# A change to a kernel

A Trainium2 kernel in Tile. Each change is traced through the code before it is run; then its result is given, and at the end why.

## The reference

~~~python
import numpy as np
import jax
import jax.numpy as jnp
def _softmax(x, axis=-1):
    return jax.nn.softmax(x, axis=axis)
def _gelu(x):
    return jax.nn.gelu(x, approximate=True)
def _silu(x):
    return jax.nn.silu(x)
def _sigmoid(x):
    return jax.nn.sigmoid(x)
def _layernorm(x, axis=-1, eps=1e-5):
    m = jnp.mean(x, axis=axis, keepdims=True)
    v = jnp.var(x, axis=axis, keepdims=True)
    return (x - m) / jnp.sqrt(v + eps)
def _scatter_add(tgt, idx, src, axis=0):
    return tgt.at[idx].add(src)
def _segment_sum(src, seg, n):
    return jax.ops.segment_sum(src, seg, n)
kernel_name = 'mk_adj_preln_d2_adj_512_089c84'
def setup_inputs(seed: int = 0):
    np.random.seed(seed)
    _w = jnp.asarray
    def _rec_inputs():
        import jax
        import jax.numpy as jnp
        _gk = jax.random.key(seed)
        x = -0.0005207 + 1.001 * jax.random.normal(jax.random.fold_in(_gk, 1), (4096, 512), jnp.float32)
        _w = (1.0 + jnp.arange(4096, dtype=jnp.float32)) ** -0.5
        _w = _w / _w.mean()
        _pij = jnp.clip(0.00195312 * _w[:, None] * _w[None, :], 0.0, 1.0)
        _a = jax.random.uniform(jax.random.fold_in(_gk, 2), (4096, 4096)) < _pij
        _a = jnp.logical_or(_a, jnp.swapaxes(_a, -1, -2))
        _a = jnp.logical_or(_a, jnp.eye(4096, dtype=bool))
        _af = _a.astype(jnp.float32)
        _af = _af * jax.random.uniform(jax.random.fold_in(_gk, 3), (4096, 4096), jnp.float32, 0.05, 5.41998)
        adj = _af
        return x, adj
    x, adj = _rec_inputs()
    def _L0_gnn_setup():
        import jax, jax.numpy as jnp
        import numpy as np
        N = 4096
        DIM_IN = 512
        DIM_Q = 512
        DIM_K = 512
        N_GRAPHS = 32
        key = jax.random.key(seed)
        ks = jax.random.split(key, 9)
        x = jax.random.normal(ks[0], (N, DIM_IN), dtype=jnp.float32)
        b = jax.random.normal(ks[1], (N, N), dtype=jnp.float32)
        edge_encoding = jax.random.normal(ks[2], (N, N), dtype=jnp.float32)
        ptr = jnp.arange(N_GRAPHS + 1, dtype=jnp.int64) * (N // N_GRAPHS)
        s_in = 1.0 / np.sqrt(DIM_IN)
        Wq = jax.random.normal(ks[3], (DIM_Q, DIM_IN), dtype=jnp.float32) * s_in
        bq = jnp.zeros((DIM_Q,), dtype=jnp.float32)
        Wk = jax.random.normal(ks[4], (DIM_K, DIM_IN), dtype=jnp.float32) * s_in
        bk = jnp.zeros((DIM_K,), dtype=jnp.float32)
        Wv = jax.random.normal(ks[5], (DIM_K, DIM_IN), dtype=jnp.float32) * s_in
        bv = jnp.zeros((DIM_K,), dtype=jnp.float32)
        return {'x': x, 'b': b, 'edge_encoding': edge_encoding, 'ptr': ptr, 'Wq': Wq, 'bq': bq, 'Wk': Wk, 'bk': bk, 'Wv': Wv, 'bv': bv}
    _L0_gnn_all = _L0_gnn_setup()
    _L0_gnn_in = {k: v for k, v in _L0_gnn_all.items() if k in ('ptr', 'Wq', 'bq', 'Wk', 'bk', 'Wv', 'bv', )}
    del _L0_gnn_all
    def _L1_gnn_setup():
        import jax, jax.numpy as jnp
        import numpy as np
        N = 4096
        IN = 512
        H = 8
        D = 64
        EDGE_PROB = 0.01
        key = jax.random.key(seed)
        kx, ka, kw, ko, kd = jax.random.split(key, 5)
        x = jax.random.normal(kx, (N, IN), dtype=jnp.float32)
        adj = (jax.random.uniform(ka, (N, N)) < EDGE_PROB).astype(jnp.float32)
        adj = jnp.maximum(adj, jnp.eye(N, dtype=jnp.float32))
        W = jax.random.normal(kw, (H, IN, D), dtype=jnp.float32) * (1.0 / np.sqrt(IN))
        a_origin = jax.random.normal(ko, (H, D), dtype=jnp.float32) * 0.1
        a_dst = jax.random.normal(kd, (H, D), dtype=jnp.float32) * 0.1
        return {'x': x, 'adj': adj, 'W': W, 'a_origin': a_origin, 'a_dst': a_dst}
    _L1_gnn_all = _L1_gnn_setup()
    _L1_gnn_in = {k: v for k, v in _L1_gnn_all.items() if k in ('W', 'a_origin', 'a_dst', )}
    del _L1_gnn_all
    return {
        "x": x,
        "adj": adj,
        "L0_gnn_ptr": _L0_gnn_in["ptr"],
        "L0_gnn_Wq": _L0_gnn_in["Wq"],
        "L0_gnn_bq": _L0_gnn_in["bq"],
        "L0_gnn_Wk": _L0_gnn_in["Wk"],
        "L0_gnn_bk": _L0_gnn_in["bk"],
        "L0_gnn_Wv": _L0_gnn_in["Wv"],
        "L0_gnn_bv": _L0_gnn_in["bv"],
        "L1_gnn_W": _L1_gnn_in["W"],
        "L1_gnn_a_origin": _L1_gnn_in["a_origin"],
        "L1_gnn_a_dst": _L1_gnn_in["a_dst"],
    }
def reference(x, adj, L0_gnn_ptr, L0_gnn_Wq, L0_gnn_bq, L0_gnn_Wk, L0_gnn_bk, L0_gnn_Wv, L0_gnn_bv, L1_gnn_W, L1_gnn_a_origin, L1_gnn_a_dst):
    import jax
    import jax.numpy as jnp
    def _L0_gnn_ref(x, b, edge_encoding, ptr, Wq, bq, Wk, bk, Wv, bv):
        import jax, jax.numpy as jnp
        import numpy as np
        N = 4096
        DIM_IN = 512
        DIM_Q = 512
        DIM_K = 512
        N_GRAPHS = 32
        n = x.shape[0]
        graph_id = jnp.searchsorted(ptr, jnp.arange(n), side='right') - 1
        mask = graph_id[:, None] == graph_id[None, :]
        query = x @ Wq.T + bq
        key = x @ Wk.T + bk
        value = x @ Wv.T + bv
        scale = 1.0 / jnp.sqrt(jnp.float32(query.shape[-1]))
        a = jnp.where(mask, query @ key.T * scale, 0.0)
        scores = (a + b + edge_encoding) * jnp.where(mask, 1.0, -1000000.0)
        softmax = jax.nn.softmax(scores, axis=-1) * mask
        return softmax @ value
    def _L1_gnn_ref(x, adj, W, a_origin, a_dst):
        import jax, jax.numpy as jnp
        import numpy as np
        N = 4096
        IN = 512
        H = 8
        D = 64
        EDGE_PROB = 0.01
        mx = jnp.einsum('nf,hfd->hnd', x, W)
        s_i = jnp.einsum('hnd,hd->hn', mx, a_origin)
        t_j = jnp.einsum('hnd,hd->hn', mx, a_dst)
        logits = s_i[:, :, None] + t_j[:, None, :]
        neg_inf = jnp.finfo(logits.dtype).min
        masked = jnp.where(adj[None] > 0, logits, neg_inf)
        attn = jax.nn.softmax(masked, axis=-1)
        out_h = jnp.einsum('hij,hjd->hid', attn, mx)
        return jnp.transpose(out_h, (1, 0, 2)).reshape(N, H * D)
    h = jnp.maximum(_layernorm(x, axis=-1), 0.0)
    x = x + _L0_gnn_ref(h, adj, adj, L0_gnn_ptr, L0_gnn_Wq, L0_gnn_bq, L0_gnn_Wk, L0_gnn_bk, L0_gnn_Wv, L0_gnn_bv)
    h = jnp.maximum(_layernorm(x, axis=-1), 0.0)
    x = x + _L1_gnn_ref(h, adj, L1_gnn_W, L1_gnn_a_origin, L1_gnn_a_dst)
    return x
~~~

## The kernel

This version passes the check below. Parts that the changes do not touch are left out, as marked.

~~~python
from contextlib import ExitStack
import concourse.bass as bass
import concourse.tile as tile
from concourse import mybir
from concourse.bass import ds, ts
from concourse.masks import make_identity
from concourse._compat import with_exitstack
F32 = mybir.dt.float32
F32R = mybir.dt.float32r
BF16 = mybir.dt.bfloat16
FP8 = mybir.dt.float8e4
I32 = mybir.dt.int32
AF = mybir.ActivationFunctionType
ALU = mybir.AluOpType
AX = mybir.AxisListType
PSUM = bass.MemoryType.PSUM
DRAM = bass.MemoryType.DRAM
P = 128
N = 4096
D = 512
NT = N // P
KC = D // P
H = 8
HD = D // H
NH = N // 2
G = 2
BY = 4
B = 32
NW = NT // BY
HW = D // 2
WX = D + H
ES = D
EC = ES + H
CB = 3
CW1 = 174
EW = CB * CW1
NEG = -1.0e6
EPS = 1e-5
SCALE = float(D) ** -0.5
BIG_T = 40.0
AB = 7
MIXED = NT // 2
AHEAD = 8
LO = 8
E_MIN, E_MAX = 4.3e-18, 2.3e17
S_MIN, S_MAX = 1e-15, 1e30
ACCEPT = 1.5e-18
# ... lines 48 to 63 left out
):
    nc = tc.nc
    NPTR = ptr.shape[1]
    const = ctx.enter_context(tc.tile_pool(name="const", bufs=1))
    dram = ctx.enter_context(tc.tile_pool(name="dram", bufs=1, space=DRAM))
    small = ctx.enter_context(tc.tile_pool(name="small", bufs=4))
    a_d = dram.tile([NT, P, N // BY], F32, name="a_d")
    hT_d = dram.tile([NW, P, P // B, KC * P], F32, name="hT_d")
    x1_d = dram.tile([NT, P, D], F32, name="x1_d")
    ident = const.tile([P, P], F32, name="ident")
    make_identity(nc, ident)
    one = const.tile([P, 1], F32, name="one")
    nc.gpsimd.memset(one, 1.0)
    neghalf = const.tile([P, 1], F32, name="neghalf")
    nc.gpsimd.memset(neghalf, -0.5)
    bq_sb = const.tile([P, KC], F32, name="bq_sb")
    nc.scalar.dma_start(bq_sb, bq)
    bk_sb = const.tile([P, KC], F32, name="bk_sb")
    nc.scalar.dma_start(bk_sb, bk)
    bv_sb = const.tile([P, D], F32, name="bv_sb")
    rs_all = const.tile([P, NT], F32, name="rs_all")
    e_all = const.tile([P, NT, H], F32, name="e_all")
    den_all = const.tile([P, NT], F32, name="den_all")
    held = const.tile([P, 7], F32, name="held")
    bad_i = const.tile([1, 1], I32, name="bad_i")
    def load_adj(pool, k):
        a = pool.tile([P, NH], F32, name="a")
        nc.sync.dma_start(a, adj[ts(k // 2, P), ts(k % 2, NH)])
        return a
    def moments(src):
        stats = small.tile([P, 6], F32, name="stats")
        nc.vector.bn_stats(stats, src)
        mv = small.tile([P, 2], F32, name="mv")
        nc.vector.bn_aggr(mv, stats)
        ve = small.tile([P, 1], F32, name="ve")
        nc.gpsimd.tensor_scalar(ve, mv[:, 1:2], EPS, None, ALU.add)
        rstd = small.tile([P, 1], F32, name="rstd")
        nc.gpsimd.tensor_tensor(rstd, ve, neghalf, ALU.pow)
        return mv[:, 0:1], rstd
    def norm(src, hn, of=None):
        mean, rstd = of or moments(src)
        nc.vector.tensor_scalar(hn, src, mean, rstd, ALU.subtract, ALU.mult)
    def relu_T(ps_pool, hn, dst):
        pt = ps_pool.tile([P, KC, P], F32, name="pt")
        for k in range(KC):
            nc.tensor.transpose(pt[:, k, :], hn[:, ts(k, P)], ident)
        nc.scalar.activation(dst, pt, AF.Relu)
    def mask_bytes(a8, a, h):
        half = ts(h, NW // 2)
        a8v = a8.rearrange("p (u c q b) -> p u c b q", c=NW, q=B, b=BY)[:, :, half]
        order = ("p (c b u q) -> p u c b q", "p (c u b q) -> p u c b q")[h]
        av = a.rearrange(order, c=NW // 2, b=BY, q=B)
        for u in range(P // B):
            nc.vector.tensor_scalar(
                a8v[:, u], av[:, u], 0.0, None, ALU.is_gt, saturate=False
            )
    def load_weight(pool, src, name, pieces=1, **kw):
        t = pool.tile([P, KC, D], F32, name=name, **kw)
        n = KC // pieces
        for k in range(0, KC, n):
            nc.sync.dma_start(
                t[:, k : k + n], src[k * P : (k + n) * P].rearrange("(k p) m -> p k m", p=P)
            )
        return t
    def load_w1(pool, tmp):
        w = pool.tile([P, KC, WX], F32, name="w1x")
        nc.sync.dma_start(w[:, :, :D], w1.rearrange("(k p) m -> p k m", p=P))
        a_sb = tmp.tile([P, D], F32, name="a_sb", bufs=1)
        nc.sync.dma_start(a_sb, a_dst.to_broadcast([P, D]))
        for k in range(KC):
            wa = tmp.tile([P, D], F32, name="wa", bufs=1)
            nc.vector.tensor_tensor(wa, w[:, k, :D], a_sb, ALU.mult)
            nc.vector.tensor_reduce(
                w[:, k, D:], wa.rearrange("p (h d) -> p h d", d=HD), AX.X, ALU.add
            )
        return w
    def fold(sb, tmp, work, ps_t, ps_p):
        wkT_sb = load_weight(tmp, wkT, "wkT_sb", KC, tag="lo")
        wqT_sb = load_weight(tmp, wqT, "wqT_sb", KC, tag="lo")
        def spread_bias(b):
            pp = ps_p.tile([P, D], F32, name="pp")
            for k in range(KC):
                nc.tensor.matmul(
                    pp[:, ts(k, P)], b[:, k : k + 1].to_broadcast([P, P]), ident,
                    start=True, stop=True,
                )
            row = work.tile([P, D], F32, name="b_row", tag="hn")
            nc.scalar.copy(row, pp)
            return row
        nat = []
        for n, wT in enumerate((wkT_sb, wqT_sb)):
            w = tmp.tile([P, KC, D], F32, name=f"w{n}", tag="lo")
            for k in range(KC):
                pt = ps_t.tile([P, KC, P], F32, name="pt")
                for m in range(KC):
                    nc.tensor.transpose(pt[:, m, :], wT[:, k, ts(m, P)], ident)
                nc.scalar.copy(w[:, :, ts(k, P)], pt)
                if n == 0 and k == 0:
                    rows = [spread_bias(b) for b in (bk_sb, bq_sb)]
            nat.append(w)
        wk, wq = nat
        m_sb = sb.tile([P, KC, D], F32, name="m_sb")
        c_sb = sb.tile([P, KC], F32, name="c_sb")
        u_col = sb.tile([P, KC], F32, name="u_col")
        u_sb = sb.tile([P, D], F32, name="u_sb")
        z_sb = sb.tile([P, 1], F32, name="z_sb")
        for dst, wT, row in ((u_col, wqT_sb, rows[0]), (c_sb, wkT_sb, rows[1])):
            for k in range(KC):
                wb = work.tile([P, D], BF16, name="wb", tag="hu", bufs=1)
                nc.vector.scalar_tensor_tensor(
                    wb, wT[:, k, :], SCALE, row, ALU.mult, ALU.mult, accum_out=dst[:, k : k + 1]
                )
        zk = sb.tile([P, KC], F32, name="zk")
        zp = sb.tile([P, 1], F32, name="zp")
# ... lines 178 to 180 left out
        for m in range(KC):
            if m == 2:
                pp = ps_p.tile([P, D], F32, name="pp")
                for k in range(KC):
                    nc.tensor.matmul(
                        pp[:, ts(k, P)], u_col[:, k : k + 1].to_broadcast([P, P]), ident,
                        start=True, stop=True,
                    )
                nc.scalar.copy(u_sb, pp)
                pp = ps_p.tile([P, D], F32, name="pp")
                nc.tensor.matmul(pp[:, :1], zp.to_broadcast([P, P]), one, start=True, stop=True)
                nc.scalar.copy(z_sb, pp[:, :1])
            pp = ps_p.tile([P, D], F32, name="pp")
            for k in range(KC):
                nc.tensor.matmul(
                    pp, wq[:, k, ts(m, P)], wk[:, k, :], start=(k == 0), stop=(k == KC - 1)
                )
            nc.scalar.mul(m_sb[:, m, :], pp, SCALE)
        return m_sb, c_sb, u_sb, z_sb
    def split(e, dst):
        e3 = e.rearrange("p (c w) -> p c w", c=CB)
        nc.scalar.copy(dst[:, :, 0, :], e3)
        nc.gpsimd.tensor_sub(dst[:, :, 1, :], e3, dst[:, :, 0, :].bitcast(F32))
    def load_row(pool, i):
        row = pool.tile([P, D], F32, name="row1")
        nc.sync.dma_start(row, x1_d[ds(i, 1)].rearrange("o p d -> (o p) d"))
        return row
    def project1(ps_m, hT, w1x):
        pm = [ps_m.tile([P, D], F32, name="pp") for _ in range(2)]
        for g, n in ((1, HW + H), (0, HW)):
            for k in range(KC):
                nc.tensor.matmul(
                    pm[g][:, :n], hT[:, k, :], w1x[:, k, g * HW : g * HW + n],
                    start=(k == 0), stop=(k == KC - 1),
                )
        return pm
    def weigh(e, pm):
        for g in (1, 0):
            nc.vector.tensor_tensor(
                e[:, ts(g, HW)].rearrange("p (h d) -> p h d", d=HD),
                pm[g][:, :HW].rearrange("p (h d) -> p h d", d=HD),
                e[:, ES + g * H // 2 : ES + (g + 1) * H // 2, None].to_broadcast([P, H // 2, HD]),
                ALU.mult,
            )
    def load_mask(sb, i):
        mw = sb.tile([P, P // B, N // BY // (P // B)], F32, name="mw", bufs=1)
        for q in (0, 1, 2, 3):
            nc.sync.dma_start(
                mw[ts(q, B)],
                a_d[ds(i, 1), :, ts(q, mw.shape[2])].rearrange("o (u p) w -> (o p) u w", p=B),
            )
        at8 = sb.tile([P, NW, P, BY], FP8, name="at8", bufs=1)
# ... lines 233 to 238 left out
        at = sb.tile([P, NT, P], F32R, name="at")
        nc.vector.tensor_copy(
            at.rearrange("p (c b) q -> p c b q", b=BY), at8.rearrange("p c q b -> p c b q")
        )
        return at
    def product(pg, at, part, j, c):
        nc.tensor.matmul(
            pg[:, : 2 * CW1], at[:, j, :], part(j)[:, c].rearrange("p s w -> p (s w)"),
            start=(j == 0), stop=(j == NT - 1),
        )
    def aggregate(sb, ps_g, i, part):
        at = load_mask(sb, i)
        pg = ps_g.tile([P, CB, 512], F32, name="pg")
        for j in range(NT):
            for c in range(CB):
                product(pg[:, c], at, part, j, c)
        tot = sb.tile([P, EW], F32, name="tot")
        tot3 = tot.rearrange("p (c w) -> p c w", c=CB)
        nc.scalar.copy(tot3, pg[:, :, :CW1])
        nc.vector.tensor_tensor(tot3, tot3, pg[:, :, CW1 : 2 * CW1], ALU.add)
        return tot
    def scaled(num, r):
        v = num.rearrange("p (h d) -> p h d", d=HD)
        nc.vector.tensor_tensor(v, v, r[:, :, None].to_broadcast([P, r.shape[1], HD]), ALU.mult)
    def graphs_are_tiles(sb):
        ptr_i = sb.tile([1, NPTR], I32, name="ptr_i", tag="row3", bufs=1)
        nc.sync.dma_start(ptr_i, ptr)
        ptr_f = sb.tile([1, NPTR], F32, name="ptr_f", bufs=1)
        nc.vector.tensor_copy(ptr_f, ptr_i)
        ends_i = sb.tile([1, NT, 2], I32, name="ends_i", bufs=1)
        nc.gpsimd.iota(ends_i, pattern=[[P, NT], [P - 1, 2]], base=0, channel_multiplier=0)
        ends = sb.tile([1, NT, 2], F32, name="ends", bufs=1)
        nc.vector.tensor_copy(ends, ends_i)
        ge = sb.tile([1, NT, 2], F32, name="ge", bufs=1)
        for t0 in range(0, NT, 4):
            cmp = sb.tile([1, 8, NPTR], F32, name="cmp", bufs=1)
            nc.vector.tensor_tensor(
                cmp,
                ends[:, t0 : t0 + 4].rearrange("p t e -> p (t e)")[:, :, None].to_broadcast(
                    [1, 8, NPTR]
                ),
                ptr_f[:, None, :].to_broadcast([1, 8, NPTR]),
                ALU.is_ge,
            )
# ... lines 283 to 285 left out
        same = sb.tile([1, NT], F32, name="same", bufs=1)
        nc.vector.tensor_tensor(same, ge[:, :, 0], ge[:, :, 1], ALU.is_equal)
        later = sb.tile([1, NT - 1], F32, name="later", bufs=1)
        nc.vector.tensor_tensor(later, ge[:, 1:, 0], ge[:, : NT - 1, 1], ALU.is_gt)
        good = sb.tile([1, 2], F32, name="good", bufs=1)
        nc.vector.tensor_reduce(good[:, 0:1], same, AX.X, ALU.min)
        nc.vector.tensor_reduce(good[:, 1:2], later, AX.X, ALU.min)
        nc.vector.tensor_tensor(held[0:1, 6:7], good[:, 0:1], good[:, 1:2], ALU.mult)
    w1x = None
    parts = []
    with ExitStack() as straight:
        lo = straight.enter_context(tc.tile_pool(name="lo", bufs=LO // 2))
        with ExitStack() as prep:
            pool1 = prep.enter_context(tc.tile_pool(name="l1", bufs=1, side="right"))
            sb2 = prep.enter_context(tc.tile_pool(name="sb2", bufs=2, side="right"))
            ps_t = prep.enter_context(tc.tile_pool(name="ps_t0", bufs=3, space=PSUM))
            ps_p = prep.enter_context(tc.tile_pool(name="ps_p0", bufs=4, space=PSUM))
            def part_tile(pool, j):
                if j >= LO:
                    return pool.tile([P, CB, 2, CW1], F32R, name=f"part{j}")
                if j % 2 == 0:
                    two.append(pool.tile([P, 2, CB, 2, CW1], F32R, name=f"part{j}", tag="lo"))
                return two[-1][:, j % 2]
            two = []
            def normed1(i):
                row = sb2.tile([P, D], F32, name="row1")
                nc.sync.dma_start(row, x1_d[i])
                norm(row, row)
                hT = sb2.tile([P, KC, P], F32, name="hT1")
                relu_T(ps_t, row, hT)
                return hT
            def weights(i, pm):
                e = sb2.tile([P, EW], F32, name="e")
                nc.gpsimd.memset(e[:, EC:], 1.0)
                nc.scalar.activation(e[:, ES:EC], pm[1][:, HW : HW + H], AF.Exp)
                nc.gpsimd.tensor_copy(e_all[:, i, :], e[:, ES:EC])
                return e
            def finish(e, pm, part):
                weigh(e, pm)
                split(e, part)
                parts.append(part)
            def prepare(i, hT, part):
                pm = project1(ps_p, hT, w1x)
                finish(weights(i, pm), pm, part)
            with (
                tc.tile_pool(name="adj0", bufs=AB, side="right") as ap,
                tc.tile_pool(name="w0", bufs=1, side="right") as wp,
                tc.tile_pool(name="sb0", bufs=2, side="right") as sb,
                tc.tile_pool(name="ps_s0", bufs=1, space=PSUM) as ps_s,
            ):
                def normed(g):
                    hT = sb.tile([P, KC, G * P], F32, name="hT")
                    r = sb.tile([P, G], F32, name="r", bufs=3)
                    hns = []
                    for t in range(G):
                        hn = sb.tile([P, D], F32, name="hn")
                        norm(xg[g][:, t, :], hn)
                        relu_T(ps_t, hn, hT[:, :, ts(t, P)])
                        hns.append(hn)
                    for t, hn in enumerate(hns):
                        hu = sb.tile([P, D], BF16, name="hu", bufs=1)
                        nc.vector.scalar_tensor_tensor(
                            hu, hn, 0.0, u_sb, ALU.max, ALU.mult, accum_out=r[:, t : t + 1]
                        )
                    nc.gpsimd.tensor_scalar(r, r, z_sb, None, ALU.add)
                    return hT, r
                def queries(hT):
                    gT = sb.tile([P, KC, G * P], F32, name="gT")
                    for m in range(KC):
                        pp = ps_p.tile([P, D], F32, name="pp")
                        for k in range(KC):
                            nc.tensor.matmul(
                                pp[:, : G * P], m_sb[:, k, ts(m, P)], hT[:, k, :],
                                start=(k == 0), stop=(k == KC - 1),
                            )
                        nc.scalar.activation(
                            gT[:, m, :], pp[:, : G * P], AF.Identity, bias=c_sb[:, m : m + 1]
                        )
                    return gT
                def values(hT, t):
                    pp = ps_p.tile([P, D], F32, name="pp")
                    for k in range(KC):
                        nc.tensor.matmul(
                            pp, hT[:, k, ts(t, P)], wv[:, k, :], start=(k == 0), stop=(k == KC - 1)
                        )
                    v = sb.tile([P, D], F32, name="v", bufs=4)
                    nc.vector.tensor_add(v, pp, bv_sb)
                    return v
                def read(i, diag, sums):
                    a8 = sb.tile([P, N], FP8, name="a8", bufs=3)
                    n = 1
                    for h in range(2):
# ... lines 378 to 381 left out
                        if 0 <= own < NH:
                            nc.gpsimd.tensor_copy(diag, a[:, ds(own, P)])
                            pieces = ((0, own), (own + P, NH))
                        for c0, c1 in pieces:
                            if c0 < c1:
                                junk = sb.tile([P, NH], BF16, name="junk", bufs=1)
# ... lines 388 to 394 left out
                        if 2 * i + h + AB < 2 * NT:
                            aa[2 * i + h + AB] = load_adj(ap, 2 * i + h + AB)
                    return n
                def seen():
                    return (
                        sb.tile([P, G, P], F32, name="diag", bufs=3),
                        [small.tile([P, 4], F32, name="sums", bufs=8) for _ in range(G)],
                        [],
                    )
                def scores(g, hT, gT, r, diag, sums, counts):
                    pss = ps_s.tile([P, G, P], F32, name="pss")
                    for t in range(G):
                        for k in range(KC):
                            nc.tensor.matmul(
                                pss[:, t, :], gT[:, k, ts(t, P)], hT[:, k, ts(t, P)],
                                start=(k == 0), stop=(k == KC - 1),
                            )
                    s = sb.tile([P, G, P], F32, name="s")
                    nc.vector.scalar_tensor_tensor(s, diag, 2.0, pss, ALU.mult, ALU.add)
                    for t in range(G):
# ... lines 415 to 420 left out
                        nc.vector.reciprocal(rsum, rsum)
                    return s
                def turned(s):
                    ps = ps_s.tile([P, G, P], F32, name="pss")
                    for t in range(G):
                        nc.tensor.transpose(ps[:, t, :], s[:, t, :], ident)
                    sT = sb.tile([P, G, P], F32, name="sT")
                    nc.scalar.copy(sT, ps)
                    return sT
                def attend(sT, v, g, t):
                    i = G * g + t
                    po = ps_p.tile([P, D], F32, name="pp")
                    nc.tensor.matmul(po, sT[:, t, :], v, start=True, stop=True)
                    x1 = sb.tile([P, D], F32, name="x1")
                    nc.vector.scalar_tensor_tensor(
                        x1, po, rs_all[:, i : i + 1], xg[g][:, t, :], ALU.mult, ALU.add
                    )
                    nc.scalar.dma_start(x1_d[i], x1)
                def load_pair(g):
                    xg[g] = sb.tile([P, G, D], F32, name="xg", bufs=3)
                    nc.sync.dma_start(
                        xg[g], x[g * G * P : (g + 1) * G * P, :].rearrange("(t p) d -> p t d", p=P)
                    )
                NG = NT // G
                xg, aa = {}, {}
                m_sb, c_sb, u_sb, z_sb = fold(wp, lo, sb, ps_t, ps_p)
                load_pair(0)
                wv = load_weight(wp, wvT, "wv")
# ... lines 449 to 462 left out
                for g in range(NG):
# ... lines 464 to 469 left out
                    def look_on(t):
                        if not last:
                            i = G * (g + 1) + t
                            nlook[2].append(read(i, nlook[0][:, t, :], nlook[1][t]))
                    def prepare_on(now):
                        if now:
                            i = len(ahead)
                            ahead.append(normed1(i))
                            if i:
                                prepare(i - 1, ahead[i - 1], part_tile(lo, i - 1))
                    s = scores(g, hT, gT, r, *look)
                    prepare_on(last)
                    if not last:
                        ngT = queries(nhT)
                    sT = turned(s)
                    prepare_on(3 <= g and g % 2)
                    nvs = []
                    for t in range(G):
                        look_on(t)
                        attend(sT, vs[t], g, t)
                        prepare_on(last and t == 0)
                        if not last:
                            nvs.append(values(nhT, t))
# ... lines 493 to 496 left out
            hi = straight.enter_context(
                tc.tile_pool(name="hi", bufs=1, reuse_waits="tile")
            )
            sb4 = prep.enter_context(
                tc.tile_pool(name="sb4p", bufs=2, side="right", reuse_waits="tile")
            )
            sb5 = prep.enter_context(
                tc.tile_pool(name="sb5p", bufs=2, side="right", reuse_waits="tile")
            )
            rows, of, blocks, hTs = {}, {}, {}, {}
            def load(i):
                if i < NT:
                    name, bufs = ("rowm", 5) if i >= MIXED else ("rown", 3)
                    rows[i] = sb4.tile([P, D], F32, name=name, bufs=bufs)
                    nc.sync.dma_start(rows[i], x1_d[i])
            def turn(i):
                c, b = divmod(i, BY)
                if b == 0:
                    blocks[c] = sb4.tile([P, P // B, KC, BY, B], F32, name="blocks")
                nc.vector.transpose(
                    blocks[c][:, :, :, b], rows[i].rearrange("p (k q f) -> p q k f", k=KC, f=B)
                )
                if b == BY - 1:
                    nc.sync.dma_start(hT_d[c], blocks[c].rearrange("p q k b r -> p q (k b r)"))
            def move(c):
                hT = sb5.tile([P, P // B, KC, P], F32, name="hT4")
                for q in range(P // B):
                    nc.sync.dma_start(
                        hT[ts(q, B)].rearrange("p u k m -> p u (k m)"),
                        hT_d[c, :, q].rearrange("(u f) w -> f u w", f=B),
                    )
                for u in range(BY):
                    hTs[c * BY + u] = hT[:, u]
            E = mybir.EngineType
            with tc.manual_schedule(engines={E.DVE, E.Activation, E.Pool, E.SP}):
                n = len(ahead) - 1
                hTs[n] = ahead[n]
                before = None
                for i in (1, 2):
                    load(n + i)
                for i in range(MIXED, n + AHEAD + 2):
                    load(i)
                norm(rows[n + 1], rows[n + 1])
                for i in range(n, NT):
                    far, near = i + AHEAD, i + 2
                    near_in = near < MIXED
                    far_in = MIXED <= far < NT
                    if near + 1 < MIXED:
                        load(near + 1)
                    load(far + 2)
                    if MIXED <= far - 1 < NT:
                        turn(far - 1)
                    if (far - 2) % BY == BY - 1 and MIXED <= far - 2 < NT:
                        move((far - 2) // BY)
                    if far_in:
                        of[far] = moments(rows[far])
                    if near_in:
                        of[near] = moments(rows[near])
                    if i + 1 < MIXED:
                        hTs[i + 1] = sb2.tile([P, KC, P], F32, name="hT1")
                        relu_T(ps_t, rows[i + 1], hTs[i + 1])
                    pm = project1(ps_p, hTs[i], w1x)
                    if before:
                        finish(*before)
                    if near_in:
                        norm(rows[near], rows[near], of[near])
                    if far_in:
                        norm(rows[far], rows[far], of[far])
                    before = (weights(i, pm), pm, part_tile(lo if i < LO else hi, i))
                    if far_in:
                        nc.scalar.activation(rows[far], rows[far], AF.Relu)
                finish(*before)
        sb3 = straight.enter_context(
            tc.tile_pool(name="sb3", bufs=2, side="right", reuse_waits="tile")
        )
        ps_g = straight.enter_context(tc.tile_pool(name="ps_g3", bufs=2, space=PSUM))
        nc.gpsimd.memset(held, 1.0)
        def hold(n, src, bound, op):
            ok = sb3.tile([P, NT * H], F32, name="ok", bufs=1)
            ok = ok[:, : src.shape[1]]
            nc.vector.tensor_scalar(ok, src, bound, None, op)
            nc.vector.tensor_reduce(held[:, n : n + 1], ok, AX.X, ALU.min)
        def heads_rest(tot):
            r = small.tile([P, H], F32, name="r")
            nc.vector.tensor_scalar(r, tot[:, ES:EC], 1e-30, None, ALU.max)
            nc.vector.reciprocal(r, r)
            return r
        for i in range(NT - 1):
            row = sb3.tile([P, D], F32, name="row3", bufs=1)
            nc.sync.dma_start(row, x1_d[i])
            tot = aggregate(sb3, ps_g, i, lambda j: parts[j])
            nc.gpsimd.tensor_copy(den_all[:, i : i + 1], tot[:, ES : ES + 1])
            r = heads_rest(tot)
            num = tot[:, :D]
            scaled(num, r)
            nc.gpsimd.tensor_add(num, num, row)
            nc.scalar.dma_start(out[ts(i, P), :], num)
            if i == 1:
                graphs_are_tiles(sb3)
# ... lines 596 to 604 left out
        row = sb3.tile([P, D], F32, name="row3", bufs=1)
        nc.sync.dma_start(row, x1_d[i])
        at = load_mask(sb3, i)
        ps_l = straight.enter_context(tc.tile_pool(name="ps_l3", bufs=2, space=PSUM))
        tot = sb3.tile([P, EW], F32, name="tot")
        rb = sb3.tile([P, EW], F32, name="tot")
        for c in (CB - 1, 0, 1):
            if c == 1:
                pg = ps_g.tile([P, CB, 512], F32, name="pg")[:, 0]
            else:
                pg = ps_l.tile([P, 512], F32, name="pl")
            for j in range(NT):
                product(pg, at, lambda j: parts[j], j, c)
            part = tot[:, ts(c, CW1)]
            nc.scalar.copy(part, pg[:, :CW1])
            nc.vector.tensor_tensor(part, part, pg[:, CW1 : 2 * CW1], ALU.add)
            if c == CB - 1:
                r = heads_rest(tot)
                nc.vector.tensor_scalar(held[:, 5:6], tot[:, ES : ES + 1], 0.0, None, ALU.is_gt)
                all_held = small.tile([P, 1], F32, name="all_held")
                nc.vector.tensor_reduce(all_held, held, AX.X, ALU.min)
                nc.vector.tensor_copy(
                    rb[:, :D].rearrange("p (h d) -> p h d", d=HD),
                    r[:, :, None].to_broadcast([P, H, HD]),
                )
            if c == 0:
                pt = ps_g.tile([P, CB, 512], F32, name="pg")[:, 0, :P]
                nc.tensor.transpose(pt[:1, :], all_held, ident)
                least = small.tile([1, 1], F32, name="least")
                nc.vector.tensor_reduce(least, pt[:1, :], AX.X, ALU.min)
                nc.vector.tensor_scalar(bad_i, least, 1.0, None, ALU.is_lt)
            here = slice(c * CW1, min((c + 1) * CW1, D))
            nc.vector.tensor_tensor(tot[:, here], tot[:, here], rb[:, here], ALU.mult)
            nc.vector.tensor_tensor(tot[:, here], tot[:, here], row[:, here], ALU.add)
            nc.scalar.dma_start(out[ts(i, P), here], tot[:, here])
    bad = nc.values_load(bad_i[0:1, 0:1], min_val=0, max_val=1)
    with tc.If(bad > 0, label="general"):
        qT_d = dram.tile([NT, P, KC, P], F32, name="qT_d")
        kT_d = dram.tile([P, KC, N], F32, name="kT_d")
        v_d = dram.tile([P, NT, D], F32, name="v_d")
        gid_d = dram.tile([NT, P], F32, name="gid_d")
        with (
            tc.tile_pool(name="w0e", bufs=1) as wp,
            tc.tile_pool(name="sb0e", bufs=2) as sb,
            tc.tile_pool(name="ps_t0e", bufs=2, space=PSUM) as ps_t,
            tc.tile_pool(name="ps_p0e", bufs=2, space=PSUM) as ps_p,
        ):
            ptr_i = wp.tile([P, NPTR], I32, name="ptr_i")
            nc.sync.dma_start(ptr_i, ptr.to_broadcast([P, NPTR]))
            ptr_f = wp.tile([P, NPTR], F32, name="ptr_f")
            nc.vector.tensor_copy(ptr_f, ptr_i)
            pos_i = wp.tile([P, NT], I32, name="pos_i")
            nc.gpsimd.iota(pos_i, pattern=[[P, NT]], base=0, channel_multiplier=1)
            pos = wp.tile([P, NT], F32, name="pos")
            nc.vector.tensor_copy(pos, pos_i)
            cmp = wp.tile([P, NT, NPTR], F32, name="cmp")
            nc.vector.tensor_tensor(
                cmp, pos[:, :, None].to_broadcast([P, NT, NPTR]),
                ptr_f[:, None, :].to_broadcast([P, NT, NPTR]), ALU.is_ge,
            )
            gid = wp.tile([P, NT], F32, name="gid")
            nc.vector.tensor_reduce(gid, cmp, AX.X, ALU.add)
            pg = ps_t.tile([P, KC, P], F32, name="pt")
            nc.tensor.transpose(pg[:NT, 0, :], gid, ident)
            gT = sb.tile([NT, P], F32, name="gT")
# ... lines 670 to 674 left out
            with tc.For_i(0, NT, 1) as i:
                row = sb.tile([P, D], F32, name="row")
                nc.sync.dma_start(row, x[ds(i * P, P), :])
                hT = sb.tile([P, KC, P], F32, name="hT")
                norm(row, row)
                relu_T(ps_t, row, hT)
                for dst_d, w, b in ((qT_d, wq, bq_sb), (kT_d, wk, bk_sb)):
                    dst = sb.tile([P, KC, P], F32, name="qk")
                    for m in range(KC):
                        pp = ps_p.tile([P, D], F32, name="pp")
                        for k in range(KC):
                            nc.tensor.matmul(
                                pp[:, :P], w[:, k, ts(m, P)], hT[:, k, :],
                                start=(k == 0), stop=(k == KC - 1),
                            )
# ... lines 690 to 696 left out
                pp = ps_p.tile([P, D], F32, name="pp")
# ... lines 698 to 701 left out
                v = sb.tile([P, D], F32, name="v")
                nc.vector.tensor_add(v, pp, bv_sb)
                nc.sync.dma_start(v_d[:, ds(i, 1), :].rearrange("p o d -> p (o d)"), v)
        CW = 512
        with (
            tc.tile_pool(name="c1", bufs=1) as cp,
            tc.tile_pool(name="sb1", bufs=2) as sb,
            tc.tile_pool(name="ps_t1", bufs=2, space=PSUM) as ps_t,
            tc.tile_pool(name="ps_s1", bufs=2, space=PSUM) as ps_s,
            tc.tile_pool(name="ps_o1", bufs=1, space=PSUM) as ps_o,
        ):
            gid_b = cp.tile([P, N], F32, name="gid_b")
# ... lines 714 to 716 left out
            with tc.For_i(0, NT, 1) as i:
                a = sb.tile([P, N], F32, name="a")
                nc.sync.dma_start(a, adj[ds(i * P, P), :])
                qT = sb.tile([P, KC, P], F32, name="qT1")
                nc.sync.dma_start(qT, qT_d[ds(i, 1)].rearrange("o p k n -> (o p) k n"))
                mine = small.tile([P, 1], F32, name="mine")
                nc.sync.dma_start(mine, gid_d[ds(i, 1)].rearrange("o (p u) -> (o p) u", u=1))
                same = cp.tile([P, N], BF16, name="same1")
                nc.vector.tensor_scalar(same, gid_b, mine, None, ALU.is_equal)
                for c in range(N // CW):
                    kT = sb.tile([P, KC, CW], F32, name="kT1")
                    nc.sync.dma_start(kT, kT_d[:, :, ts(c, CW)])
                    pss = ps_s.tile([P, CW], F32, name="pss1")
# ... lines 730 to 734 left out
                    qk = sb.tile([P, CW], F32, name="qk")
                    nc.vector.scalar_tensor_tensor(qk, pss, SCALE, sm, ALU.mult, ALU.mult)
                    nc.vector.scalar_tensor_tensor(qk, ac, 2.0, qk, ALU.mult, ALU.add)
                    f = sb.tile([P, CW], F32, name="f")
                    nc.vector.tensor_scalar(f, sm, 1.0 - NEG, NEG, ALU.mult, ALU.add)
                    nc.vector.tensor_tensor(ac, qk, f, ALU.mult)
                nmax = small.tile([P, 1], F32, name="nmax")
                nc.vector.tensor_reduce(nmax, a, AX.X, ALU.max, negate=True)
                rsum = small.tile([P, 1], F32, name="rsum")
# ... lines 744 to 746 left out
                po = ps_o.tile([P, D], F32, name="po1")
                for c in range(N // CW):
                    v = sb.tile([P, CW // P, D], F32, name="v1")
                    nc.sync.dma_start(v, v_d[:, ts(c, CW // P), :])
                    pt = ps_t.tile([P, KC, P], F32, name="pt")
                    for u in range(CW // P):
                        nc.tensor.transpose(pt[:, u, :], a[:, ds(c * CW + u * P, P)], ident)
                    sT = sb.tile([P, CW // P, P], F32, name="sT1")
# ... lines 755 to 760 left out
                row = sb.tile([P, D], F32, name="row")
# ... lines 762 to 764 left out
        with (
            tc.tile_pool(name="l1e", bufs=1) as pool1,
            tc.tile_pool(name="ps_t3", bufs=1, space=PSUM) as ps_t,
        ):
            parts_e = pool1.tile([P, NT, CB, 2, CW1], F32R, name="parts_e")
            with tc.tile_pool(name="w1e", bufs=1) as sb:
                w1x = load_w1(pool1, sb)
            t_all = pool1.tile([P, NT, H], F32, name="t_all")
            hsum = pool1.tile([P, NT, KC], F32, name="hsum")
            mx_sum = pool1.tile([P, D], F32, name="mx_sum")
            done = pool1.tile([P, NT, H], F32, name="done")
            nc.vector.memset(done, 0.0)
            shift = pool1.tile([P, H], F32, name="shift")
            levels_i = pool1.tile([1, 1], I32, name="levels_i")
            with tc.tile_pool(name="ps_m3", bufs=2, space=PSUM) as ps_m:
                with tc.tile_pool(name="sb3e", bufs=2) as sb, tc.For_i(0, NT, 1) as i:
                    hT = sb.tile([P, KC, P], F32, name="hT1")
# ... lines 782 to 791 left out
                hs = small.tile([P, KC], F32, name="hs")
                nc.vector.tensor_reduce(hs, hsum.rearrange("p t k -> p k t"), AX.X, ALU.add)
                pm = ps_m.tile([P, D], F32, name="pp")
# ... lines 795 to 800 left out
            mm = small.tile([P, 2, H], F32, name="mm")
# ... lines 802 to 804 left out
            pt = ps_t.tile([P, KC, P], F32, name="pt")
            nc.tensor.transpose(pt[: 2 * H, 0, :], mm.rearrange("p a h -> p (a h)"), ident)
            mcol = small.tile([2 * H, 1], F32, name="mcol")
            nc.vector.tensor_reduce(mcol, pt[: 2 * H, 0, :], AX.X, ALU.max)
            pb = ps_t.tile([P, KC, P], F32, name="pt")
# ... lines 810 to 814 left out
            span = small.tile([P, H], F32, name="span")
            nc.vector.tensor_tensor(span, shift, pb[:, 0, H : 2 * H], ALU.add)
            levels = small.tile([P, 1], F32, name="levels")
# ... lines 818 to 823 left out
            with tc.For_i(0, n_levels, 1):
                with (
                    tc.tile_pool(name="sb4", bufs=2) as sb,
                    tc.tile_pool(name="ps_m4", bufs=2, space=PSUM) as ps_m,
                ):
                    def level_rows(i, row):
                        hT = sb.tile([P, KC, P], F32, name="hT1")
# ... lines 831 to 833 left out
                        te = small.tile([P, H], F32, name="te")
                        nc.vector.tensor_tensor(te, pm[1][:, HW : HW + H], shift, ALU.subtract)
                        nc.vector.tensor_scalar(te, te, 0.0, None, ALU.min)
                        e = sb.tile([P, EW], F32, name="e")
# ... lines 838 to 843 left out
                    with tc.For_i(MIXED, NT, BY) as i:
                        for u in range(BY):
                            row = sb.tile([P, D], F32, name="row1")
# ... lines 847 to 852 left out
                with (
                    tc.tile_pool(name="sb5", bufs=1) as sb,
                    tc.tile_pool(name="ps_g5", bufs=1, space=PSUM) as ps_g,
                    tc.For_i(0, NT, 1) as i,
                ):
                    sofar = sb.tile([P, D], F32, name="sofar")
                    nc.sync.dma_start(sofar, out[ds(i * P, P), :])
                    tot = aggregate(sb, ps_g, i, lambda j: parts_e[:, j])
                    alone = small.tile([P, 1], F32, name="alone")
                    nc.vector.tensor_scalar(alone, tot[:, EC : EC + 1], 0.0, None, ALU.is_equal)
                    n_alone = small.tile([P, 1], F32, name="n_alone")
                    nc.vector.tensor_scalar(n_alone, alone, float(N), None, ALU.mult)
                    den = small.tile([P, H], F32, name="den")
# ... lines 866 to 869 left out
                    take = small.tile([P, H], F32, name="take")
# ... lines 871 to 873 left out
                    r = small.tile([P, H], F32, name="r")
# ... lines 875 to 883 left out
):
# ... lines 885 to 902 left out
    for name, v in ins.items():
        v = np.ascontiguousarray(v)
        arrays[name] = v
        args.append(
            nc.dram_tensor(name, v.shape, mybir.dt.from_np(v.dtype), kind="ExternalInput").ap()
        )
    args.append(nc.dram_tensor("out", (N, D), F32, kind="ExternalOutput").ap())
# ... lines 910 to 914 left out
~~~

## The check

Each version is built for the chip and then run in the instruction-level simulator with its race detector on. The run must end, and the outputs must be finite and agree with the reference within bounds. A version can fail by a data race, a semaphore race, a deadlock, NaN or inf, wrong values, a read of memory that it has not written, or a refusal by the build. The simulator fills memory that was never written with NaN and refuses most reads of bytes that still belong to an earlier tile. Tile gives a tile its slot at its first write; tiles of one tag take their slots in the order in which the code first writes them, while other ready work may be reordered; a deadlock over slots is found when the kernel is built.

## Change 1, to the kernel above

~~~diff
--- before.py
+++ after.py
@@ -197,10 +197,14 @@
                 )
             nc.scalar.mul(m_sb[:, m, :], pp, SCALE)
         return m_sb, c_sb, u_sb, z_sb
-    def split(e, dst):
+    def split(e, dst, later=False):
         e3 = e.rearrange("p (c w) -> p c w", c=CB)
         nc.scalar.copy(dst[:, :, 0, :], e3)
-        nc.gpsimd.tensor_sub(dst[:, :, 1, :], e3, dst[:, :, 0, :].bitcast(F32))
+        def low():
+            nc.gpsimd.tensor_sub(dst[:, :, 1, :], e3, dst[:, :, 0, :].bitcast(F32))
+        if later:
+            return low
+        low()
     def load_row(pool, i):
         row = pool.tile([P, D], F32, name="row1")
         nc.sync.dma_start(row, x1_d[ds(i, 1)].rearrange("o p d -> (o p) d"))
@@ -214,8 +218,8 @@
                     start=(k == 0), stop=(k == KC - 1),
                 )
         return pm
-    def weigh(e, pm):
-        for g in (1, 0):
+    def weigh(e, pm, halves=(1, 0)):
+        for g in halves:
             nc.vector.tensor_tensor(
                 e[:, ts(g, HW)].rearrange("p (h d) -> p h d", d=HD),
                 pm[g][:, :HW].rearrange("p (h d) -> p h d", d=HD),
@@ -320,10 +324,10 @@
                 nc.scalar.activation(e[:, ES:EC], pm[1][:, HW : HW + H], AF.Exp)
                 nc.gpsimd.tensor_copy(e_all[:, i, :], e[:, ES:EC])
                 return e
-            def finish(e, pm, part):
-                weigh(e, pm)
-                split(e, part)
+            def finish(e, pm, part, halves=(1, 0), later=False):
+                weigh(e, pm, halves)
                 parts.append(part)
+                return split(e, part, later)
             def prepare(i, hT, part):
                 pm = project1(ps_p, hT, w1x)
                 finish(weights(i, pm), pm, part)
@@ -537,35 +541,47 @@
                 for i in range(MIXED, n + AHEAD + 2):
                     load(i)
                 norm(rows[n + 1], rows[n + 1])
-                for i in range(n, NT):
+                low = lambda: None
+                for i in range(n, NT - AHEAD + 2):
                     far, near = i + AHEAD, i + 2
-                    near_in = near < MIXED
-                    far_in = MIXED <= far < NT
                     if near + 1 < MIXED:
                         load(near + 1)
                     load(far + 2)
-                    if MIXED <= far - 1 < NT:
+                    if MIXED < far <= NT:
                         turn(far - 1)
-                    if (far - 2) % BY == BY - 1 and MIXED <= far - 2 < NT:
-                        move((far - 2) // BY)
-                    if far_in:
+                    if far % BY == 1 and MIXED + BY < far:
+                        move(far // BY - 1)
+                    low()
+                    if far < NT:
                         of[far] = moments(rows[far])
-                    if near_in:
+                    if near < MIXED:
                         of[near] = moments(rows[near])
                     if i + 1 < MIXED:
                         hTs[i + 1] = sb2.tile([P, KC, P], F32, name="hT1")
                         relu_T(ps_t, rows[i + 1], hTs[i + 1])
                     pm = project1(ps_p, hTs[i], w1x)
                     if before:
-                        finish(*before)
-                    if near_in:
+                        low = finish(*before, later=True)
+                    if near < MIXED:
                         norm(rows[near], rows[near], of[near])
-                    if far_in:
+                    if far < NT:
                         norm(rows[far], rows[far], of[far])
-                    before = (weights(i, pm), pm, part_tile(lo if i < LO else hi, i))
-                    if far_in:
+                    e = weights(i, pm)
+                    halves = (1, 0)
+                    if i < MIXED:
+                        halves = (0,)
+                        for h in range(H // 2, H):
+                            nc.scalar.mul(
+                                e[:, ts(h, HD)], pm[1][:, ts(h - H // 2, HD)],
+                                e[:, ES + h : ES + h + 1],
+                            )
+                    before = (e, pm, part_tile(lo if i < LO else hi, i), halves)
+                    if far < NT:
                         nc.scalar.activation(rows[far], rows[far], AF.Relu)
+                low()
                 finish(*before)
+            for i in range(NT - AHEAD + 2, NT):
+                prepare(i, hTs[i], part_tile(hi, i))
         sb3 = straight.enter_context(
             tc.tile_pool(name="sb3", bufs=2, side="right", reuse_waits="tile")
         )
~~~

### Trace

1. The diff, in order.
 - `split` gains `later`. The ACT copy to `dst[:, :, 0, :]` stays immediate, while the Pool `tensor_sub` to `dst[:, :, 1, :]` goes into a closure `low`.
 - `weigh` gains `halves`, which selects the PSUM tiles `pm[1]`, `pm[0]`.
 - `finish` passes both on and returns the closure. `parts.append` moves ahead of `split`.
 - The loop over `i` ends at `NT - AHEAD + 2` = 26 instead of 32. The guards for `turn`, `move`, `moments` and `norm` are rewritten.
 - `low()` is called after `move` in each trip and once after the loop.
 - For `i < MIXED`, four `nc.scalar.mul` write `e` columns 256..511 from `pm[1]`, and `halves` becomes `(0,)`.
 - Blocks 26..31 go through `prepare` outside the manual schedule.

2. What is `n`? `prepare_on` is true for odd g from 3 to 15 (seven times), for `prepare_on(last)` once, and for `last and t == 0` once. That is nine, so `len(ahead)` is 9 and `n` is 8. It fits `LO = 8`, since `prepare(i - 1, ...)` has filled parts 0..7, and also `range(MIXED, n + AHEAD + 2)` = 16, 17. Lines near that loop are left out, but the printed counts agree with the constants.

3. Does dropping `MIXED <= far` reach a missing row? The first trip has i = 8, far = 16, near = 10. `rows[16]` was loaded by `range(16, 18)`, and `rows[10]` by `for i in (1, 2)`. After that far only grows, so `far < NT` equals the old guard. Row 18 comes from `load(far + 2)` in the first trip, ahead of its use at i = 10.

4. `turn`: the old guard gave far - 1 in 16..31. The new `MIXED < far <= NT` gives far 17..32, which is far - 1 in 16..31. At i = 8 far is 16 and nothing turns, as before. At i = 24 far is 32 and `turn(31)` runs. Identical.

5. `move`: the old guard took far - 2 in {19, 23, 27, 31}, so far in {21, 25, 29, 33} and c in {4, 5, 6, 7}. In the new one `far % 4 == 1 and 20 < far` admits 21, 25, 29, 33 with `far // 4 - 1` = 4, 5, 6, 7. The last needs i = 25, which is exactly the last trip of `range(8, 26)`. So `hTs[28..31]` exist before the tail, and 24..27 came at i = 21.

6. Did trips 26..31 do anything else that is now lost? There far is at least 34 and near at least 28, so no load, turn, move, moments or norm was active. Only `project1`, `finish` of the previous block and `weights` remained, and `prepare` does those.

7. Is each `low` called exactly once, with the right tile?
 - Trip 8: the initial lambda runs, and `before` is None.
 - Trip 9: the lambda runs again, then `low` becomes L8.
 - Trip 10: L8 runs, then `low` becomes L9.
 - Trip 25: L23 runs, then `low` becomes L24.
 - After the loop: L24 runs, then `finish(*before)` with `later=False` runs L25 itself.

 `e3` and `dst` are locals of each `split` call, so a closure cannot pick up a later block. Both halves of every part are written before `aggregate` reads them.

8. Does the delayed subtraction outlive its `e` slot? Tag `e` in `sb2` has two buffers, so e(i) takes the slot of e(i-2). In trip i, L(i-2) is emitted before `weights(i)` emits `nc.gpsimd.memset(e[:, EC:], 1.0)`. Concretely, trip 10 runs L8 and then gives e10 the slot of e8. In the tail e26 follows L24, and e27 follows L25. The last reader always precedes the new first write in code order, and slot release covers it.

9. Can the fixed queue orders form a cycle? Pool in trip i holds L(i-2), the moments' small operations, the memset of e(i), and the copy to `e_all`. L(i-2) needs ACT's split copy from trip i-1, which needs DVE's `weigh` from trip i-1. Those need PE results and ACT and Pool work of earlier trips. DVE's `norm` in trip i needs Pool's `rstd` of the same trip, placed after L(i-2), which does not need that `norm`. ACT's Exp in trip i needs `project1(i)`, whose input comes from earlier ACT, DMA or trip work. Every edge points backward in emission order, so no cycle appears.

10. Are the new ACT products the right numbers? For h = 4, `ts(4, 64)` is columns 256..319 of `e`, the source is `pm[1][:, 0:64]`, and the scale is column 512 + 4. For h = 7 they are 448..511, 192..255 and column 519. The old `weigh` with g = 1 paired the same columns with `e[:, 516:520]`. For i in 8..15 `halves` is `(0,)`, so DVE fills columns 0..255 only. From i = 16 on DVE does both. `before` carries its own `halves`, so at i = 16 block 15 is still finished with `(0,)`.

11. Are the `mul` operands legal and written? ACT reads PSUM and writes fp32 SBUF. The Trainium skill's ScalarE page allows scale as a `[128,1]` per-partition pointer operand, and `e[:, ES + h : ES + h + 1]` is that in fp32. Its bytes come from the Exp just ahead on the same queue. Program order alone would not protect that read: the Vector page reports a ScalarE accumulator output read stale as the next `scale`. Tile tracks the read-after-write and emits the wait. The one open point is whether `nc.scalar.mul` takes an access pattern in place of a constant; the printed call passes `SCALE` only. Nothing printed refuses it.

12. PSUM: do ACT and DVE meet in one bank? `pm[0]` and `pm[1]` are separate tiles of `[P, D]` fp32, 2 KiB each, one bank apiece. For i < 16 ACT alone reads `pm[1]` and DVE reads `pm[0]`. From 16 on ACT's Exp and DVE's product share `pm[1]`, and the product needs Exp's result. `ps_p0` has four slots: pm(i) reuses those of pm(i-2), whose last reads are in `finish` during trip i-1 at the latest. That closes it.

13. The tail: `prepare(i, hTs[i], part_tile(hi, i))` sits inside `prep`, so `sb2`, `sb5` and `ps_p` are alive. `hT4` has two slots; move(7) takes move(5)'s, whose blocks 20..23 were projected before trip 25. Blocks 26, 27 read move(6)'s tile, which nobody replaces. `parts` order: 24 in trip 25, 25 after the loop, then 26..31, total 32. `part_tile` draws a distinct name per block from `hi`. The rest of the code sees no shared index, since `for i in range(NT - 1)` rebinds `i`.

14. Weighing: guards, block order and closures reproduce the earlier arithmetic. No new tile is allocated, so space does not grow. The riskiest new access is the deferred read of `e` and `dst` by `low`, closed by `low()` standing ahead of `weights(i)` in the trip that reuses the slot. The remaining doubt is the pointer scale in `nc.scalar.mul`. The forecast is a pass.

Verdict before the run: it passes the check (chance of passing: 88 in 100).

### Result

The version passed the check.

## Why change 1 passed

A near version produced NaN or inf:

~~~text
NonfiniteError: hT_d_64 has 65536 nan elements, 100%
~~~

From that version to this one:

~~~diff
--- before.py
+++ after.py
@@ -550,5 +550,5 @@
                     if MIXED < far <= NT:
                         turn(far - 1)
-                    if far % BY == 1 and MIXED < far:
+                    if far % BY == 1 and MIXED + BY < far:
                         move(far // BY - 1)
                     low()
~~~

The place most easily broken is the rewritten guard on `move`. `turn` writes `hT_d[c]` only when `b == BY - 1`, and its arguments run 16..31, so only `hT_d[4]` to `hT_d[7]` are ever written. `if far % BY == 1 and MIXED + BY < far` admits far = 21, 25, 29, 33, giving `far // BY - 1` = 4, 5, 6, 7, each one trip after `turn` stored that block.

The near version's `MIXED < far` also admits far = 17, at i = 9, and calls `move(3)`. Nothing writes `hT_d[3]`. Its DMA source `hT_d[c, :, q]` holds 128 x 512 = 65536 elements, the message's count, all NaN because the simulator fills unwritten memory with NaN. The message names the tensor; which `q` it met is not printed.

`hTs[12]` to `hTs[15]` would later be replaced by the `hT1` tiles before `project1` used them, so the read itself is the fault. The older loop excluded it with `MIXED <= far - 2 < NT`, which rejects far - 2 = 15.

The deciding rule, that a read needs an earlier write, comes from the check's stated NaN fill together with the code. The deferred `low()` also holds: it is emitted before `weights(i)` reuses the slot.

On a chip. No chip run of this version is shown, and a pass in the simulator leaves that open.

The trace in hindsight. The forecast was right. Step 5 decided it: it listed the admitted values 21, 25, 29, 33 and the blocks 4 to 7, which is exactly what the near version upsets by one extra value. Step 14 ranked the deferred `low` as riskiest, while the near run broke at `move`; step 5 had already closed that place. The result settles step 11's doubt: `nc.scalar.mul` accepts a per-partition access pattern as its factor in this build. Step 2 leaned partly on left-out lines, but its count of nine agrees with `LO` and with `range(MIXED, n + AHEAD + 2)`.

To carry over. When a pipelined loop's block guard is rewritten in modular form, list every value it admits, the first above all, and match each block read from DRAM to the trip that stored it.
